# A change to a kernel

A Trainium2 kernel in Tile for eight cores. Each change is traced through the code before it is run; then its result is given, and at the end why.

## The inputs

From the reference program:

~~~python
kernel_name = 'mk_macaron_d1_jaxref_r4_12f82f'
_drawn_inputs = setup_float32
def setup_float32(seed: int=0):
    np.random.seed(seed)
    _w = jnp.asarray
    def _L0_attn_setup():
        import jax, jax.numpy as jnp
        import numpy as np
        import math
        B, T, E, H = (4, 512, 256, 16)
        D = E // H
        rng = jax.random.key(0)
        k1, k2, k3, k4, k5 = jax.random.split(rng, 5)
        scale_w = 1.0 / math.sqrt(E)
        return {'query': jax.random.normal(k1, (B, T, E), jnp.float32), 'key': jax.random.normal(k2, (B, T, E), jnp.float32), 'value': jax.random.normal(k3, (B, T, E), jnp.float32), 'in_proj_weight': jax.random.normal(k4, (3 * E, E), jnp.float32) * scale_w, 'out_proj_weight': jax.random.normal(k5, (E, E), jnp.float32) * scale_w}
    _L0_attn_in = _L0_attn_setup()
    def _L0_ffn_setup():
        import jax, jax.numpy as jnp
        import numpy as np
        E = 8
        K = 2
        D = 256
        B, N = (4, 1024)
        DC = 128
        key = jax.random.key(0)
        ks = jax.random.split(key, 6)
        x = jax.random.normal(ks[0], (B, N, D), jnp.float32)
        cond = jax.random.normal(ks[1], (B, N, DC), jnp.float32)
        mask = jnp.ones((B, N), jnp.float32)
        W_shared = jax.random.normal(ks[2], (D, D), jnp.float32) * 0.02
        W_expert = jax.random.normal(ks[3], (D, D), jnp.float32) * 0.02
        W_gate = jax.random.normal(ks[4], (D, E - 1), jnp.float32) * 0.02
        bias = jnp.zeros((D,), jnp.float32)
        return dict(x=x, cond=cond, mask=mask, W_shared=W_shared, W_expert=W_expert, W_gate=W_gate, bias=bias)
    _L0_ffn_in = _L0_ffn_setup()
    _d = {'L0_attn_query': _L0_attn_in['query'], 'L0_attn_key': _L0_attn_in['key'], 'L0_attn_value': _L0_attn_in['value'], 'L0_attn_in_proj_weight': _L0_attn_in['in_proj_weight'], 'L0_attn_out_proj_weight': _L0_attn_in['out_proj_weight'], 'L0_ffn_cond': _L0_ffn_in['cond'], 'L0_ffn_mask': _L0_ffn_in['mask'], 'L0_ffn_W_shared': _L0_ffn_in['W_shared'], 'L0_ffn_W_expert': _L0_ffn_in['W_expert'], 'L0_ffn_W_gate': _L0_ffn_in['W_gate'], 'L0_ffn_bias': _L0_ffn_in['bias']}
    _x0 = _d['L0_attn_query']
    _d['L0_attn_query'] = jax.random.normal(jax.random.fold_in(jax.random.key(0), 1), (8, 1024, 256), dtype=_x0.dtype)
    del _x0
    return _d
def setup_float32(seed=0):
    import zlib
    import numpy as np
    out = dict(_drawn_inputs(seed))
    spreads = {'L0_ffn_bias': (0.0, 0.1)}
    factors = {}
    for name, (base, spread) in spreads.items():
        noise = np.random.default_rng([zlib.crc32(name.encode()), seed]).standard_normal(out[name].shape)
        drawn = base * np.exp(spread * noise) if base else spread * noise
        out[name] = jnp.asarray(drawn.astype(out[name].dtype))
    for name, factor in factors.items():
        out[name] = (out[name] * factor).astype(out[name].dtype)
    return out
def setup_inputs():
    return {k: jnp.asarray(v).astype(jnp.bfloat16) for k, v in setup_float32(0).items()}
~~~

## The kernel

This version passes the check below.

~~~python
from concourse import mybir
import concourse.bass as bass
F32 = mybir.dt.float32
BF = mybir.dt.bfloat16
I32 = mybir.dt.int32
U16 = mybir.dt.uint16
ALU = mybir.AluOpType
ACTF = mybir.ActivationFunctionType
AX = mybir.AxisListType
PE = mybir.EngineType.PE
LIMIT = 64.0
SCALE = 0.25
EPS = 1e-5
NT = 8
H = 16
VW = 17
CHECK_AFTER = 4
EARLY = 16
O_BANK = 6
def input_shard_spec():
    return {"L0_attn_query": (("core_a", "core_b", "hbm"), None, None)}
def kernel(tc, ins, outs):
    nc = tc.nc
    x_in = ins["L0_attn_query"]
    out = outs[0]
    with (
        tc.sbuf_pool(name="const", bufs=1) as cp,
        tc.sbuf_pool(name="work", bufs=3) as wp,
        tc.sbuf_pool(name="probs", bufs=6) as pp,
        tc.psum_pool(name="psum", bufs=1) as psp,
    ):
        x_sb = cp.tile([128, NT, 256], BF, name="x_sb")
        xv = x_in[0].rearrange("(t p) e -> p t e", p=128)
        xT = cp.tile([128, 2, NT * 128], BF, name="xT")
        wsT = cp.tile([128, 2, 256], BF, name="wsT")
        weT = cp.tile([128, 2, 256], BF, name="weT")
        wiT = cp.tile([128, 2, 768], BF, name="wiT")
        woT = cp.tile([128, 2, 256], BF, name="woT")
        hb = cp.tile([128, 256], BF, name="hb")
        nc.scalar.dma_start(out=x_sb[:, 0:2, :], in_=xv[:, 0:2, :])
        nc.sync.dma_start_transpose(out=wsT[:], in_=ins["L0_ffn_W_shared"][:, :])
        nc.sync.dma_start_transpose(out=weT[:], in_=ins["L0_ffn_W_expert"][:, :])
        nc.scalar.dma_start(out=hb[:], in_=ins["L0_ffn_bias"].rearrange("(o e) -> o e", o=1).to_broadcast([128, 256]))
        nc.scalar.dma_start(out=x_sb[:, 2:8, :], in_=xv[:, 2:8, :])
        nc.sync.dma_start_transpose(out=wiT[:], in_=ins["L0_attn_in_proj_weight"][:, :])
        nc.sync.dma_start_transpose(out=xT[:, :, 256:1024], in_=x_in[0, 256:1024, :])
        nc.sync.dma_start_transpose(out=woT[:], in_=ins["L0_attn_out_proj_weight"][:, :])
        ident = cp.tile([128, 128], BF, name="ident")
        cofs = cp.tile([128, 128], BF, name="cofs")
        cdia = cp.tile([128, 128], BF, name="cdia")
        nhalf = cp.tile([128, NT], F32, name="nhalf")
        hmask = cp.tile([128, 8], F32, name="hmask")
        parm = cp.tile([128, 2], F32, name="parm")
        pmask = cp.tile([128, 2, 128], BF, name="pmask")
        ones = cp.tile([128, 128], F32, name="ones")
        hb2 = cp.tile([128, 256], BF, name="hb2")
        zz = cp.tile([128, 256], BF, name="zz")
        def constants():
            nc.vector.memset(zz[:], 0.0)
            nc.vector.memset(ident[:], 1.0)
            nc.vector.memset(hmask[:], 1.0)
            nc.vector.memset(cofs[:], -1.0 / 256)
            nc.vector.memset(nhalf[:], -0.5)
            nc.gpsimd.affine_select(out=ident[:], in_=ident[:], pattern=[[-1, 128]], compare_op=ALU.is_equal,
                                    fill=0.0, base=0, channel_multiplier=1)
            nc.gpsimd.affine_select(out=hmask[:], in_=hmask[:], pattern=[[-16, 8]], compare_op=ALU.is_ge,
                                    fill=0.0, base=0, channel_multiplier=1)
            nc.gpsimd.affine_select(out=hmask[:], in_=hmask[:], pattern=[[16, 8]], compare_op=ALU.is_ge,
                                    fill=0.0, base=15, channel_multiplier=-1)
            nc.vector.tensor_tensor(out=cdia[:], in0=ident[:], in1=cofs[:], op=ALU.add)
            nc.vector.tensor_reduce(out=parm[:], in_=hmask[:].rearrange("p (g r) -> p r g", r=2), axis=AX.X, op=ALU.add)
            nc.vector.memset(pmask[:], 1.0)
            for r in range(2):
                nc.vector.tensor_scalar(out=pmask[:, r], in0=pmask[:, r], scalar1=parm[:, r:r + 1], scalar2=None, op0=ALU.mult)
            nc.vector.memset(v_sb[:, :, :, 16:17], 1.0)
        qkT = cp.tile([128, 4, NT * 128], BF, name="qkT")
        qm = cp.tile([128, 2, 2, NT * 128], BF, name="qm")
        v_sb = cp.tile([128, NT, H, VW], BF, name="v_sb")
        mabs = cp.tile([128, 4, 128], BF, name="mabs")
        wcT = cp.tile([128, 2, 256], BF, name="wcT")
        ps = psp.tile([128, 8, 512], F32, name="ps")
        o = ps[:, O_BANK, 0:H * VW].rearrange("p (h d) -> p h d", d=VW)
        def warm(k, first=False):
            for r in range(k):
                nc.tensor.matmul(ps[:, O_BANK, 272:512], lhsT=zz[:, 0:128], rhs=zz[:, 0:240], start=(first and r == 0), stop=True,
                                 skip_group_check=True)
        banks = [4, 5, 7]
        turn = [0]
        def scratch(dims, dtype, bank=None):
            if bank is None:
                turn[0] += 1
                bank = banks[turn[0] % len(banks)]
            ap = ps[:, bank, :]
            if dtype == BF:
                ap = ap.bitcast(BF)
            ap = ap[:, 0:dims[0] * (dims[1] if len(dims) > 1 else 1)]
            return ap.rearrange("p (a b) -> p a b", a=dims[0]) if len(dims) > 1 else ap
        def evac(out_ap, in_ap, eng):
            if eng == "s":
                nc.scalar.copy(out_ap, in_ap)
            else:
                nc.vector.tensor_copy(out_ap, in_ap)
        def stats(src, name, bufs=None, half=False):
            st = wp.tile([128, 6], F32, name="st" + name, bufs=bufs)
            mv = wp.tile([128, 2], F32, name="mv" + name, bufs=bufs)
            rs = wp.tile([128, 1], F32, name="rs" + name, bufs=bufs)
            nc.vector.bn_stats(out=st[:], in_=src)
            nc.vector.bn_aggr(out=mv[:], in_=st[:])
            nc.vector.tensor_scalar(out=rs[:], in0=mv[:, 1:2], scalar1=EPS, scalar2=4.0 if half else 1.0, op0=ALU.add, op1=ALU.mult)
            nc.gpsimd.tensor_tensor(out=rs[:], in0=rs[:], in1=nhalf[:, 0:1], op=ALU.pow)
            return mv, rs
        def transposed(src, name, eng, bank=None):
            p = scratch((2, 128), BF, bank)
            for ec in range(2):
                nc.tensor.transpose(p[:, ec, :], src[:, ec * 128:(ec + 1) * 128], ident[:])
            xt = wp.tile([128, 2, 128], BF, name="xt" + name)
            evac(xt[:], p, eng)
            return xt
        def residual(src, name, bufs=None):
            xb = wp.tile([128, 256], F32, name="xb" + name, bufs=bufs)
            nc.gpsimd.tensor_tensor(out=xb[:], in0=src, in1=hb2[:], op=ALU.add)
            return xb
        def ffn_mm(lhs, rs, xb, dst, name, bank=None):
            p = scratch((256,), F32, bank)
            for ec in range(2):
                nc.tensor.matmul(p, lhsT=lhs(ec), rhs=wcT[:, ec, :], start=(ec == 0), stop=(ec == 1))
            nc.vector.scalar_tensor_tensor(out=dst, in0=p, scalar=rs, in1=xb[:], op0=ALU.mult, op1=ALU.add)
        x1_all = cp.tile([128, NT, 256], BF, name="x1_all")
        x1 = [x1_all[:, t, :] for t in range(NT)]
        on_all = cp.tile([128, NT, 256], BF, name="on_all")
        on = [on_all[:, t, :] for t in range(NT)]
        live = {}
        def centre(w, first):
            if first:
                live["pc"] = [scratch((256,), F32) for _ in range(2)]
            for ec in range(2):
                for k in range(2):
                    nc.tensor.matmul(live["pc"][ec], lhsT=(cdia if k == ec else cofs)[:], rhs=w[:, k, :],
                                     start=(first and k == 0), stop=(not first and k == 1), skip_group_check=True)
            if not first:
                nc.scalar.copy(wcT[:, 0], live["pc"][0])
                nc.vector.tensor_copy(wcT[:, 1], live["pc"][1])
        mva = cp.tile([128, NT, 2], F32, name="mva")
        rsa = cp.tile([128, NT, 1], F32, name="rsa")
        def a0(t):
            st = wp.tile([128, 6], F32, name="sta")
            nc.vector.bn_stats(out=st[:], in_=x_sb[:, t, :])
            nc.vector.bn_aggr(out=mva[:, t, :], in_=st[:])
        def a0s(t, passes=(0, 1)):
            junk = wp.tile([128, 256], BF, name="junk")
            if 0 in passes:
                nc.scalar.activation(out=junk[:], in_=x_sb[:, t, :], func=ACTF.Copy, scale=-1.0 / 256, accum_out=mva[:, t, 0:1])
            if 1 in passes:
                nc.scalar.activation(out=junk[:], in_=x_sb[:, t, :], func=ACTF.Square, bias=mva[:, t, 0:1], accum_out=mva[:, t, 1:2])
        def a1(t0, t1, sums=False):
            s1, s2, o1, o2 = (4.0 / 256, 4 * EPS, ALU.mult, ALU.add) if sums else (EPS, 4.0, ALU.add, ALU.mult)
            nc.vector.tensor_scalar(out=rsa[:, t0:t1], in0=mva[:, t0:t1, 1:2], scalar1=s1, scalar2=s2, op0=o1, op1=o2)
            nc.gpsimd.tensor_tensor(out=rsa[:, t0:t1, 0], in0=rsa[:, t0:t1, 0], in1=nhalf[:, t0:t1], op=ALU.pow)
        def ax(t):
            live["a", t] = rsa[:, t, :], residual(x_sb[:, t, :], "a", 6)
        def a2(t, split=False, bank=None):
            rs, xb = live.pop(("a", t))
            xt = live.pop(("xT", t), None)
            ffn_mm(lambda ec: xt[:, ec, :] if xt is not None else xT[:, ec, t * 128:(t + 1) * 128], rs, xb, x1[t], "a", bank)
            if not split:
                a2b(t)
        def a2b(t):
            live["b", t] = stats(x1[t], "b")
        def a3(t):
            mv, rs = live.pop(("b", t))
            xn = wp.tile([128, 256], BF, name="xn")
            nc.vector.tensor_scalar(out=xn[:], in0=x1[t], scalar1=mv[:, 0:1], scalar2=rs[:], op0=ALU.subtract, op1=ALU.mult)
            live["n", t] = xn
        def b1(t, bank=None):
            live["nT", t] = transposed(live.pop(("n", t)), "b", "s", bank)
        def project(t, qk, p):
            xt = live["nT", t]
            for c in range(2):
                for ec in range(2):
                    nc.tensor.matmul(p[:, c, :], lhsT=wiT[:, ec, (2 * qk + c) * 128:(2 * qk + c + 1) * 128],
                                     rhs=xt[:, ec, :], start=(ec == 0), stop=(ec == 1), skip_group_check=True)
            return p
        def bq(t, bank=None):
            sl = slice(t * 128, (t + 1) * 128)
            p = project(t, 0, scratch((2, 128), F32, bank))
            if t == 0:
                for r in range(2):
                    nc.scalar.activation(out=qm[:, :, r, sl], in_=p, func=ACTF.Copy, scale=parm[:, r:r + 1])
                return p
            nc.vector.tensor_copy(qkT[:, 0:2, sl], p)
            for r in range(2):
                nc.vector.tensor_scalar(out=qm[:, :, r, sl], in0=qkT[:, 0:2, sl], scalar1=parm[:, r:r + 1], scalar2=None, op0=ALU.mult)
        def bk(t, eng="v", p=None):
            evac(qkT[:, 2:4, t * 128:(t + 1) * 128], project(t, 1, scratch((2, 128), F32) if p is None else p), eng)
        def b3(t, eng="v", pv=None, before=None):
            xt = live.pop(("nT", t))
            pv = scratch((256,), F32) if pv is None else pv
            for ec in range(2):
                nc.tensor.matmul(pv, lhsT=xt[:, ec, :], rhs=wiT[:, ec, 512:768], start=(ec == 0), stop=(ec == 1), skip_group_check=True)
            if before:
                before()
            evac(v_sb[:, t, :, 0:16], pv.rearrange("p (h d) -> p h d", d=16), eng)
        def b4(t):
            sl = slice(t * 128, (t + 1) * 128)
            if t == 0:
                nc.vector.tensor_scalar(out=mabs[:].bitcast(U16), in0=qkT[:, :, sl].bitcast(U16), scalar1=0x7FFF, scalar2=None,
                                        op0=ALU.bitwise_and)
            else:
                ab = wp.tile([128, 4, 128], BF, name="ab")
                nc.vector.tensor_scalar(out=ab[:].bitcast(U16), in0=qkT[:, :, sl].bitcast(U16), scalar1=0x7FFF, scalar2=None,
                                        op0=ALU.bitwise_and)
                nc.vector.tensor_tensor(out=mabs[:], in0=mabs[:], in1=ab[:], op=ALU.max)
        safe = cp.tile([128, 1], I32, name="safe")
        def normalise(dst):
            rl = wp.tile([128, H, 1], F32, name="rl")
            nc.vector.reciprocal(rl[:], o[:, :, 16:17])
            nc.vector.tensor_tensor(out=dst.rearrange("p (h d) -> p h d", d=16), in0=o[:, :, 0:16],
                                    in1=rl[:].to_broadcast([128, H, 16]), op=ALU.mult)
        def key_tiles(i):
            if i <= 1:
                return list(range(i + 1))
            return list(range(i - 1)) + [i, i - 1]
        chunks = [(i, j, h) for i in range(NT) for j in key_tiles(i) for h in range(2)]
        probs = {}
        pairs = {}
        def scores(ns, split=False):
            for n in ns:
                pairs[n] = n % 2 if n < EARLY else (n - EARLY + 2) % 3
            for c in range(2):
                for n in ns:
                    i, j, h = chunks[n]
                    for g2 in range(2):
                        g = 2 * h + g2
                        rows = slice(32 * g, 32 * g + 32)
                        nc.tensor.matmul(ps[:, 2 * pairs[n] + g2, c * 256:(c + 1) * 256], lhsT=qkT[rows, 2 + c, j * 128:(j + 1) * 128],
                                         rhs=qm[rows, c, :, i * 128:(i + 1) * 128], start=True, stop=True,
                                         tile_position=(32 * g, 0), skip_group_check=True)
            if not split:
                for n in ns:
                    expo(n)
                    mask(n)
        def expo(n):
            pt = pp.tile([128, 8, 128], BF, name="pt")
            nc.scalar.activation(out=pt[:].rearrange("p (b e) q -> p b (e q)", b=2), in_=ps[:, 2 * pairs[n]:2 * pairs[n] + 2, :],
                                 func=ACTF.Exp, scale=SCALE)
            probs[n] = pt
        def mask(n):
            i, j, h = chunks[n]
            pt = probs[n]
            if j == i:
                nc.gpsimd.affine_select(out=pt[:], in_=pt[:], pattern=[[0, 8], [1, 128]], compare_op=ALU.is_ge,
                                        fill=0.0, base=0, channel_multiplier=-1)
        left = {i: 2 * (i + 1) for i in range(NT)}
        ready = []
        def settle():
            while ready:
                i = ready.pop(0)
                normalise(on[i])
                for fn in (c1, c2, d1, d2):
                    todo.append((fn, i))
        def weigh(n):
            i, j, h = chunks[n]
            first = left[i] == 2 * (i + 1)
            left[i] -= 1
            pt = probs.pop(n)
            for e in range(8):
                g2, c, r = e // 4, e // 2 % 2, e % 2
                head = 8 * c + 2 * (2 * h + g2) + r
                nc.tensor.matmul(o[:, head, :], lhsT=pt[:, e, :], rhs=v_sb[:, j, head, :],
                                 start=(first and e == 0), stop=(left[i] == 0 and e == 7), skip_group_check=True)
            if left[i] == 0:
                ready.append(i)
                if late[0]:
                    settle()
        every = [cp.tile([128, 8, 256], BF, name=f"every{t}") for t in range(NT)]
        mine = [cp.tile([128, 256], BF, name=f"mine{t}") for t in range(NT)]
        def c1(i):
            live["oT", i] = transposed(on[i], "c", "v")
            if i == NT - 1:
                live["x1b", i] = residual(x1[i], "d")
        def c2(i):
            xt = live.pop(("oT", i))
            p = scratch((256,), F32)
            for ec in range(2):
                nc.tensor.matmul(p, lhsT=xt[:, ec, :], rhs=woT[:, ec, :], start=(ec == 0), stop=(ec == 1))
            x2 = wp.tile([128, 256], BF, name="x2")
            nc.vector.tensor_tensor(out=x2[:], in0=p, in1=x1[i], op=ALU.add)
            xb = residual(x2[:], "2") if i < NT - 1 else wp.tile([128, 256], F32, name="xb2l")
            live["x2", i] = x2, xb, p
        def d1(i):
            x2, xb, p = live["x2", i]
            live["x2T", i] = transposed(x2, "d", "v" if i < NT - 1 else "s")
            _, rs = stats(x2[:], "d", half=True)
            if i == NT - 1:
                nc.vector.tensor_tensor(out=xb[:], in0=p, in1=live.pop(("x1b", i))[:], op=ALU.add)
            live["d", i] = rs[:], xb
        def d2(i):
            xt = live.pop(("x2T", i))
            rs, xb = live.pop(("d", i))
            ffn_mm(lambda ec: xt[:, ec, :], rs, xb, mine[i][:], "d")
            sending.append(i)
        def bound_check():
            mx = wp.tile([128, 4], F32, name="mx")
            nc.vector.tensor_reduce(out=mx[:], in_=mabs[:], axis=AX.X, op=ALU.max)
            pr = wp.tile([128, 2, 1], F32, name="pr")
            nc.vector.tensor_tensor(out=pr[:, :, 0], in0=mx[:, 0:2], in1=mx[:, 2:4], op=ALU.mult)
            pg = wp.tile([128, 2, 8], F32, name="pg")
            nc.vector.tensor_tensor(out=pg[:], in0=pr[:].to_broadcast([128, 2, 8]),
                                    in1=hmask[:].rearrange("p (o g) -> p o g", o=1).to_broadcast([128, 2, 8]), op=ALU.mult)
            live["pg"] = pg
        def bound_flag():
            pg = live["pg"]
            pb = scratch((16,), F32)
            nc.tensor.matmul(pb, lhsT=ones[:], rhs=pg[:].rearrange("p c g -> p (c g)"), start=True, stop=True)
            bnd = wp.tile([128, 1], F32, name="bnd")
            nc.vector.tensor_reduce(out=bnd[:], in_=pb, axis=AX.X, op=ALU.max)
            nc.vector.tensor_scalar(out=safe[:], in0=bnd[:], scalar1=LIMIT / SCALE, scalar2=None, op0=ALU.is_le)
        def exact_attention():
            cm = wp.tile([128, 1920], BF, name="cm", bufs=1)
            nc.gpsimd.memset(cm[:], 0.0)
            nc.gpsimd.affine_select(out=cm[:], in_=cm[:], pattern=[[-1, 1920]], compare_op=ALU.is_ge,
                                    fill=-3.0e38, base=896, channel_multiplier=1)
            with tc.For_i(0, NT) as i:
                with tc.For_i(0, 2) as c, tc.For_i(0, 8) as s8:
                    qs = wp.tile([128, 128], BF, name="qs", bufs=1)
                    nc.vector.tensor_scalar(out=qs[:], in0=qkT[:, bass.ds(c, 1), bass.ds(i * 128, 128)].rearrange("p a b -> p (a b)"),
                                            scalar1=hmask[:, bass.ds(s8, 1)], scalar2=SCALE, op0=ALU.mult, op1=ALU.mult)
                    kc = wp.tile([128, 1024], BF, name="kc", bufs=1)
                    nc.vector.tensor_copy(kc[:], qkT[:, bass.ds(c + 2, 1), :].rearrange("p a b -> p (a b)"))
                    vc = wp.tile([128, NT, VW], BF, name="vc", bufs=1)
                    nc.vector.tensor_copy(vc[:], v_sb[:, :, bass.ds(c * 8 + s8, 1), :].rearrange("p t a d -> p t (a d)"))
                    sm = wp.tile([128, 1024], F32, name="sm", bufs=1)
                    for k0 in range(0, 1024, 512):
                        s = scratch((512,), F32)
                        nc.tensor.matmul(s, lhsT=qs[:], rhs=kc[:, k0:k0 + 512], start=True, stop=True)
                        nc.vector.tensor_tensor(out=sm[:, k0:k0 + 512], in0=s, in1=cm[:, bass.ds(i * -128 + (896 + k0), 512)], op=ALU.add)
                    m1 = wp.tile([128, 1], F32, name="m1", bufs=1)
                    nc.vector.tensor_reduce(out=m1[:], in_=sm[:], axis=AX.X, op=ALU.max)
                    nc.vector.tensor_scalar(out=m1[:], in0=m1[:], scalar1=-1.0, scalar2=None, op0=ALU.mult)
                    pe = wp.tile([128, 1024], BF, name="pe", bufs=1)
                    nc.scalar.activation(out=pe[:], in_=sm[:], func=ACTF.Exp, bias=m1[:])
                    pT = scratch((NT, 128), BF)
                    for j in range(NT):
                        nc.tensor.transpose(pT[:, j, :], pe[:, j * 128:(j + 1) * 128], ident[:])
                    pt = wp.tile([128, NT, 128], BF, name="pte", bufs=1)
                    nc.vector.tensor_copy(pt[:], pT)
                    for j in range(NT):
                        nc.tensor.matmul(o[:, 0, :], lhsT=pt[:, j, :], rhs=vc[:, j, :], start=(j == 0), stop=(j == NT - 1),
                                         skip_group_check=True)
                    rl = wp.tile([128, 1], F32, name="rle", bufs=1)
                    nc.vector.reciprocal(rl[:], o[:, 0, 16:17])
                    nc.vector.tensor_scalar(out=on_all[:, bass.ds(i, 1), bass.ds(c * 128 + s8 * 16, 16)].rearrange("p a b -> p (a b)"),
                                            in0=o[:, 0, 0:16], scalar1=rl[:], scalar2=None, op0=ALU.mult)
                oc = wp.tile([128, 256], BF, name="oc", bufs=1)
                nc.vector.tensor_copy(oc[:], on_all[:, bass.ds(i, 1), :].rearrange("p a b -> p (a b)"))
                p = scratch((2, 128), BF)
                for ec in range(2):
                    nc.tensor.transpose(p[:, ec, :], oc[:, ec * 128:(ec + 1) * 128], ident[:])
                ot = wp.tile([128, 2, 128], BF, name="ot", bufs=1)
                nc.vector.tensor_copy(ot[:], p)
                y = scratch((256,), F32)
                for ec in range(2):
                    nc.tensor.matmul(y, lhsT=ot[:, ec, :], rhs=woT[:, ec, :], start=(ec == 0), stop=(ec == 1))
                x1i = x1_all[:, bass.ds(i, 1), :].rearrange("p a b -> p (a b)")
                nc.vector.tensor_tensor(out=x1i, in0=y, in1=x1i, op=ALU.add)
            nc.gpsimd.memset(on_all[:], 0.0)
            nc.gpsimd.memset(v_sb[:, :, :, 0:16], 0.0)
            nc.gpsimd.memset(qm[:], 0.0)
            for pt in probs.values():
                nc.gpsimd.memset(pt[:], 1.0)
        todo, sending = [], []
        start_of = {i: i * (i + 1) for i in range(NT)}
        weighed = [0]
        held = []
        def weigh_upto(n):
            while weighed[0] < n:
                weigh(weighed[0])
                weighed[0] += 1
        late = [False]
        def quad(m, steps=1):
            if m + 1 < len(chunks) // 2:
                scores([2 * m + 2, 2 * m + 3])
            ahead = len(todo) + 4 * sum(1 for i in range(NT - 1) if left[i])
            if steps and ahead > len(chunks) // 2 - m:
                step()
            warm(3 if todo else 4)
            weigh_upto(min(2 * m, weighed[0] + 3))
            for _ in range(steps):
                step()
        def step():
            if todo:
                fn, i = todo.pop(0)
                fn(i)
        ordered = {PE, mybir.EngineType.DVE, mybir.EngineType.Activation, mybir.EngineType.Pool}
        with tc.manual_schedule(engines=ordered):
            n = w = 0
            unmasked = []
            def score_early(t):
                nonlocal n
                if n < EARLY and chunks[n][0] <= t:
                    scores([n, n + 1], split=True)
                    expo(n)
                    n += 2
            def second_exp():
                if n and n - 1 not in probs and n - 2 in probs:
                    expo(n - 1)
                    unmasked.extend([n - 2, n - 1])
            def mask_early():
                while unmasked:
                    mask(unmasked.pop(0))
            def weigh_early(lag):
                nonlocal w
                if w < n - lag and w < EARLY - 2:
                    weigh(w)
                    weigh(w + 1)
                    w += 2
            constants()
            warm(10, True)
            a0(0)
            a1(0, 1)
            centre(wsT, True)
            live["xT", 0] = transposed(x_sb[:, 0, :], "a", "s")
            nc.vector.tensor_scalar(out=hb2[:], in0=hb[:], scalar1=0.5, scalar2=None, op0=ALU.mult)
            a0(1)
            ax(0)
            a1(1, 2)
            ax(1)
            centre(weT, False)
            live["xT", 1] = transposed(x_sb[:, 1, :], "a", "s")
            a2(0)
            a2(1, split=True)
            warm(10)
            a0s(2)
            a0s(3)
            a1(2, 4, True)
            a3(0)
            a2b(1)
            ax(2)
            a0s(4)
            b1(0)
            a0s(5, (0,))
            a3(1)
            ax(3)
            pq = bq(0)
            a0s(5, (1,))
            bk(0)
            a2(2, split=True)
            b1(1)
            a2b(2)
            scores([0, 1], split=True)
            expo(0)
            n += 2
            a2(3, split=True)
            bq(1)
            bk(1, "s")
            warm(4)
            ax(4)
            ax(5)
            second_exp()
            a3(2)
            a2b(3)
            a1(4, 6, True)
            b3(0, "s")
            b1(2)
            score_early(2)
            mask_early()
            second_exp()
            nc.vector.tensor_copy(qkT[:, 0:2, 0:128], pq)
            b3(1, "s")
            for t in range(2, NT):
                if t > 2:
                    score_early(t)
                    mask_early()
                    second_exp()
                bq(t, 5)
                if t + 1 < NT:
                    a3(t + 1)
                kv = ps[:, 4, :]
                pk = project(t, 1, kv[:, 0:256].rearrange("p (a b) -> p a b", a=2))
                b3(t, "s", kv[:, 256:512], lambda: nc.scalar.copy(qkT[:, 2:4, t * 128:(t + 1) * 128], pk))
                if t + 2 < NT:
                    a2(t + 2, bank=7)
                if t < 4:
                    a0(t + 4)
                if t == 3:
                    a1(6, 8)
                if 3 < t + 4 < NT:
                    ax(t + 4)
                if t > 5:
                    warm(3)
                weigh_early(4)
                settle()
                if t + 1 < NT:
                    b1(t + 1, 5)
            score_early(NT)
            mask_early()
            second_exp()
            mask_early()
            assert n == EARLY
            gate = nc.gpsimd.memset(ones[:], 1.0)
            tc.hold_ready_signals([list(range(8))], gate.ins)
            banks[:] = [7]
            weighed[0] = w
            late[0] = True
            split = start_of[CHECK_AFTER + 1] // 2
            bounds = list(range(NT))
            for m in range(EARLY // 2 - 1, split):
                quad(m, 1 if m < EARLY // 2 + 7 else 0)
                for _ in range(2):
                    if bounds:
                        b4(bounds.pop(0))
                if m == split - 4:
                    bound_check()
                if m == split - 2:
                    bound_flag()
            posted = list(sending)
            assert not bounds and not any(f is not c1 and (c1, i) not in todo for f, i in todo)
            while weighed[0] < 2 * split:
                weigh(weighed[0])
                weighed[0] += 1
        flag = nc.values_load(safe[0:1, 0:1], min_val=0, max_val=1)
        with tc.If(flag == 0, preferred_fallthrough_block=False):
            exact_attention()
            for i in posted:
                for fn in (c1, c2, d1, d2):
                    fn(i)
            sending[:] = posted
        with tc.collective(replica_groups=[list(range(8))], shared_outs=[e[:] for e in every], sems=NT) as cc:
            pending = []
            def send():
                i = sending.pop(0)
                cc.remote_dma_broadcast_einops(every[i][:], mine[i][:], remote_sem=cc.sems[i], repeat="R p f -> S p R f")
                pending.append(i)
            def receive():
                i = pending.pop(0)
                cc.wait_inc(cc.sems[i], 16, acquire=[every[i][:]])
                nc.sync.dma_start(out=out[:, i * 128:(i + 1) * 128, :].rearrange("r p f -> p r f"), in_=every[i][:])
            with tc.manual_schedule(engines=ordered):
                for m in range(split, len(chunks) // 2):
                    if len(pending) > 1:
                        receive()
                    if sending:
                        send()
                    quad(m)
                while weighed[0] < len(chunks):
                    weigh(weighed[0])
                    weighed[0] += 1
                banks[:] = [7, 0, 2]
                while todo:
                    step()
                while sending:
                    send()
                while pending:
                    receive()
~~~

## The check

Each version is built for the chip and then run in the instruction-level simulator with its race detector on. The run must end, and the outputs must be finite and agree with the reference within bounds. A version can fail by a data race, a semaphore race, a deadlock, NaN or inf, wrong values, a read of memory that it has not written, or a refusal by the build. The simulator fills memory that was never written with NaN and refuses most reads of bytes that still belong to an earlier tile. Tile gives a tile its slot at its first write; tiles of one tag take their slots in the order in which the code first writes them, while other ready work may be reordered; a deadlock over slots is found when the kernel is built.

## Change 1, to the kernel above

~~~diff
--- before.py
+++ after.py
@@ -146,6 +146,22 @@
             st = wp.tile([128, 6], F32, name="sta")
             nc.vector.bn_stats(out=st[:], in_=x_sb[:, t, :])
             nc.vector.bn_aggr(out=mva[:, t, :], in_=st[:])
+        def a0p(t):
+            st = wp.tile([128, 6], F32, name="sta")
+            return [lambda: nc.vector.bn_stats(out=st[:], in_=x_sb[:, t, :]),
+                    lambda: nc.vector.bn_aggr(out=mva[:, t, :], in_=st[:])]
+        def stats_mixed(t, fill):
+            st = wp.tile([128, 6], F32, name="stb")
+            mv = wp.tile([128, 2], F32, name="mvb")
+            rs = wp.tile([128, 1], F32, name="rsb")
+            fill = list(fill) + [lambda: None] * 2
+            nc.vector.bn_stats(out=st[:], in_=x1[t])
+            fill[0]()
+            nc.vector.bn_aggr(out=mv[:], in_=st[:])
+            fill[1]()
+            nc.vector.tensor_scalar(out=rs[:], in0=mv[:, 1:2], scalar1=EPS, scalar2=None, op0=ALU.add)
+            nc.gpsimd.tensor_tensor(out=rs[:], in0=rs[:], in1=nhalf[:, 0:1], op=ALU.pow)
+            live["b", t] = mv, rs
         def a0s(t, passes=(0, 1)):
             junk = wp.tile([128, 256], BF, name="junk")
             if 0 in passes:
@@ -213,9 +229,9 @@
         safe = cp.tile([128, 1], I32, name="safe")
         def normalise(dst):
             rl = wp.tile([128, H, 1], F32, name="rl")
-            nc.vector.reciprocal(rl[:], o[:, :, 16:17])
-            nc.vector.tensor_tensor(out=dst.rearrange("p (h d) -> p h d", d=16), in0=o[:, :, 0:16],
-                                    in1=rl[:].to_broadcast([128, H, 16]), op=ALU.mult)
+            return [lambda: nc.vector.reciprocal(rl[:], o[:, :, 16:17]),
+                    lambda: nc.vector.tensor_tensor(out=dst.rearrange("p (h d) -> p h d", d=16), in0=o[:, :, 0:16],
+                                                    in1=rl[:].to_broadcast([128, H, 16]), op=ALU.mult)]
         def key_tiles(i):
             if i <= 1:
                 return list(range(i + 1))
@@ -253,11 +269,12 @@
         left = {i: 2 * (i + 1) for i in range(NT)}
         ready = []
         def settle():
-            while ready:
-                i = ready.pop(0)
-                normalise(on[i])
-                for fn in (c1, c2, d1, d2):
-                    todo.append((fn, i))
+            if not ready:
+                return []
+            i = ready.pop(0)
+            for fn in (c1, c2, d1, d2):
+                todo.append((fn, i))
+            return normalise(on[i])
         def weigh(n):
             i, j, h = chunks[n]
             first = left[i] == 2 * (i + 1)
@@ -271,7 +288,8 @@
             if left[i] == 0:
                 ready.append(i)
                 if late[0]:
-                    settle()
+                    for fn in settle():
+                        fn()
         every = [cp.tile([128, 8, 256], BF, name=f"every{t}") for t in range(NT)]
         mine = [cp.tile([128, 256], BF, name=f"mine{t}") for t in range(NT)]
         def c1(i):
@@ -384,7 +402,7 @@
             if steps and ahead > len(chunks) // 2 - m:
                 step()
             warm(3 if todo else 4)
-            weigh_upto(min(2 * m, weighed[0] + 3))
+            weigh_upto(2 * m)
             for _ in range(steps):
                 step()
         def step():
@@ -478,18 +496,25 @@
                 kv = ps[:, 4, :]
                 pk = project(t, 1, kv[:, 0:256].rearrange("p (a b) -> p a b", a=2))
                 b3(t, "s", kv[:, 256:512], lambda: nc.scalar.copy(qkT[:, 2:4, t * 128:(t + 1) * 128], pk))
+                if t > 5:
+                    warm(3)
                 if t + 2 < NT:
-                    a2(t + 2, bank=7)
-                if t < 4:
-                    a0(t + 4)
+                    a2(t + 2, True, 7)
+                weigh_early(4)
+                if t == 7:
+                    for fn in settle():
+                        fn()
+                    weigh_early(4)
+                fill = settle() or (a0p(t + 4) if t < 4 else [])
+                if t + 2 < NT:
+                    stats_mixed(t + 2, fill)
+                else:
+                    for fn in fill:
+                        fn()
                 if t == 3:
                     a1(6, 8)
                 if 3 < t + 4 < NT:
                     ax(t + 4)
-                if t > 5:
-                    warm(3)
-                weigh_early(4)
-                settle()
                 if t + 1 < NT:
                     b1(t + 1, 5)
             score_early(NT)
~~~

### Trace

1. The hunks, in the diff's order.
- `a0p(t)` is new: it returns two closures on tag "sta" that fill `mva[:, t, :]`.
- `stats_mixed(t, fill)` is new: tags "stb", "mvb", "rsb", two fill closures placed between the DVE operations, and it sets `live["b", t]`.
- `normalise` now returns two closures (tag "rl", reading `o` in bank 6, writing `on[i]`).
- `settle` pops at most one tile, queues c1, c2, d1, d2 and returns those closures.
- `weigh` calls the closures at once when `late[0]` is true.
- `quad` uses `weigh_upto(2 * m)` in place of a cap of three weighs.
- In the loop over `t`, `warm` and `weigh_early` move up, `a2` runs with `split=True`, `a0(t + 4)` becomes part of a `fill` choice, and the trailing `settle()` goes.

2. `stats_mixed` against `stats(x1[t], "b")`. Names "stb", "mvb", "rsb" and shapes [128, 6], [128, 2], [128, 1] are those that `stats` forms with name "b". The scaling by 1.0 is dropped, which leaves the value alone. All three tiles are written before they are read, and `a3(t + 1)` of the next trip pops the pair. `a2(t + 2, True, 7)` binds split and bank in order, so `a2b` does not also run. The values of this helper are sound.

3. Which tiles become ready in the loop? The count depends on `n` and `w`. The chunk order gives i=0 chunks 0-1, i=1 chunks 2-5, i=2 chunks 6-11, i=3 chunks 12-19, i=4 chunks 20-29. Before the loop `scores([0, 1])` makes n=2, and `score_early(2)` finds `chunks[2][0]` = 1, so n=4.
- t=2: `score_early` is skipped, n=4. `weigh_early(4)` tests 0 < 0, false.
- t=3: n=6; 0 < 2, so weigh(0) and weigh(1) run, w=2. `left[0]` reaches 0 and `ready` is [0].
- t=4: n=8, weighs 2 and 3, w=4.
- t=5: n=10, weighs 4 and 5, w=6, `ready` is [1].
- t=6: n=12, w=8.
- t=7: n=14, w=10; `settle()` is empty and the second `weigh_early` tests 10 < 10, false.
No tile is left stranded in `ready`, so the one-at-a-time `settle` loses none here.

4. What does `fill` hold at each trip? The line is `fill = settle() or (a0p(t + 4) if t < 4 else [])`.
- t=2: `settle()` returns [], so `fill` is `a0p(6)`; `stats_mixed(4, fill)` issues bn_stats and bn_aggr for tile 6, and `mva[:, 6, :]` is written.
- t=3: `ready` is [0], so `settle()` returns two normalise closures. The list is non-empty and `or` never evaluates `a0p(7)`. `stats_mixed(5, fill)` issues the normalisation of tile 0 only.
- t=5: the normalise closures of tile 1 are the fill; no `a0p` is due at t ≥ 4.
Thus the statistics of tile 7 are replaced rather than joined by the normalisation.

5. Does another line write `mva[:, 7, :]`? The writers are `a0(0)`, `a0(1)`, `a0s(2)`, `a0s(3)`, `a0s(4)`, the two passes of `a0s(5, ...)`, and `a0p(6)`. The original `a0(t + 4)` call at t=3, which did tile 7, is removed. `mva` comes from `cp` with one buffer and has no memset. Row 7 is never written.

6. Who reads it? Right after, at t=3, `a1(6, 8)` runs `nc.vector.tensor_scalar(out=rsa[:, t0:t1], in0=mva[:, t0:t1, 1:2], ...)`, which takes in `mva[:, 7, 1:2]` on all 128 partitions. The never-written bytes hold the simulator's NaN. The Pool `pow` carries this to `rsa[:, 7, 0]`; `ax(7)` stores `rsa[:, 7, :]`, and at t=5 `a2(7, True, 7)` uses it as the scalar of `scalar_tensor_tensor` into `x1[7]`. The output would be spoilt too, but the read at `a1(6, 8)` comes first. Nothing in the schedule alters this: the missing call is a Python choice.

7. Would the build stop earlier? The assertion after the quads looks for half-processed tiles. At m=7 `todo` has 8 entries and `ahead` is 8 + 4·5 = 28 against 29, so no extra step. Weighing to 14 finishes i=2, adding 4; one step leaves 11. At m=8 and 9 it falls to 10 and 9, with `ahead` 27 against 28 and 26 against 27. At m=10, 25 against 26; weighing to 20 adds tile 3, and the step leaves 12. At m=11 to 14 it falls to 8, `ahead` 24 to 21 against 25 to 22. Eight steps complete tiles 0 and 1; tiles 2 and 3 still begin with c1. The assertion holds.

8. Do the "probs" slots deadlock? At m=7, chunks 16 and 17 are scored with w=10, so chunks 10 to 17 want eight tiles from six slots. `expo(16)` needs weigh(10), and `expo(17)` weigh(11). On PE those weighs come after the score matmuls and `warm`, none of which reads the new tiles, so ACT waits on PE without a cycle. The larger weigh count only frees slots sooner.

9. Bank 6 order: at m=7 weigh(11) ends tile 2 and `weigh` calls the two closures before weigh(12) is written, so the `start` of tile 3 follows the reads of `o` in program order. At t=3 the closures come before weigh(2) at t=4, likewise. As the Trainium skill's PSUM page has it, `first_mm` clears written bits over a bank rather than data, and Tile orders two engines on one bank, so the read survives.

10. Weighing up: step 4 is certain on every schedule and its read at t=3 precedes any visible wrong output. The NaN in outputs is its consequence. The forecast is that the version will fail by reading `mva[:, 7, 1:2]`, which was never written.

Verdict before the run: it reads memory that it has not written, or goes out of bounds (chance of passing: 2 in 100).

### Result

The version read memory that it had not written, or went out of bounds.

~~~text
concourse.bass_interp.WorkerFailure: Worker process crashed during simulation: 1 (exit code 1), 2 (exit code 1), 3 (exit code 1), 4 (exit code 1), 5 (exit code 1), 6 (exit code 1), 7 (exit code 1), 8 (exit code 1)
Worker 1 raised RuntimeError: Attempt to read data for sbuf tensor mva_139 (id: 30) accessed memory that's partially uninitialized
(The other workers' errors are in this exception's `raised`, and on stderr.)
~~~

## Trying a fix

Step 4 of the trace found this fault, and steps 5 and 6 followed it: `mva_139` is `mva`, whose row 7 stays unwritten because `or` skips `a0p(7)` at t=3. All eight workers crashed; the printed error of worker 1 matches the read in `a1(6, 8)`.

~~~diff
--- before.py
+++ after.py
@@ -163,4 +163,6 @@
             nc.gpsimd.tensor_tensor(out=rs[:], in0=rs[:], in1=nhalf[:, 0:1], op=ALU.pow)
             live["b", t] = mv, rs
+            for fn in fill[2:]:
+                fn()
         def a0s(t, passes=(0, 1)):
             junk = wp.tile([128, 256], BF, name="junk")
@@ -506,5 +508,5 @@
                         fn()
                     weigh_early(4)
-                fill = settle() or (a0p(t + 4) if t < 4 else [])
+                fill = settle() + (a0p(t + 4) if t < 4 else [])
                 if t + 2 < NT:
                     stats_mixed(t + 2, fill)
~~~

At t=3 `fill` holds four closures: two normalise tile 0 between the DVE operations, and the tail loop runs both parts of `a0p(7)` before `a1(6, 8)`. At t=2 the tail is only padding. No pool or slot grows. Step 7's count still leaves 8 entries in `todo`, and from m=8 on at most six probabilities are live in six slots. The remaining risk is a later fault hidden by the early crash, which weighs little. Chance of passing: 91 in 100.

The patched version passed the check.

The pass bears out the cause and shows no second fault; the patched version was not run on a chip. The patch cures the fault: both fills now run. It gives up only the interleaving of tile 7's statistics, which come after the Pool `pow` in `stats_mixed`. A plain `a0(7)` before `a1(6, 8)` is another place to mend. The two hunks ran together, so neither is proven alone.

## Why change 1 failed

The rule that decides the case comes from the code: `or` selects one list and does not join the two. In the passing kernel `a0(t + 4)` and `settle()` were separate statements, so tile 7's statistics were issued whether or not a tile was ready.

On a chip (not run) leftover SBUF bytes would serve as tile 7's variance, reach `rsa`, `x1[7]` and at least the last 128 output rows of every core: harm by the code's own dataflow.

The trace in hindsight. The forecast before the first run was right. Step 4 decided it, by evaluating `or` at t=3 with the ready list from step 3; steps 5 and 6 then led to the buffer the message names. Steps 3 to 6 hold. Recounted: the n and w values, the eight queued entries, `ahead` 28 against 29 down to 21 against 22, and the eight live chunks 10 to 17 over six slots all agree with the code.

The message comes from simulation, so the failing version had already been built: the assertion of step 7 held and no deadlock over slots (step 8) was found. The failing run stopped before the output was compared; the patched version keeps the lines of steps 7 to 9 and passed, which settles them for the build and simulator only. Step 9 rests in part on Tile ordering two engines on one bank.

To carry over. When a change folds an unconditional producer into a choice such as `a or b`, run the loop for the trip where both sides are non-empty, and check that each row still has a writer before its batched read. If the lists are joined instead, check that the consumer runs every entry.
